# A change to a kernel

A Trainium2 kernel in Tile. Each change is traced through the code before it is run; then its result is given, and at the end why.

## The inputs

The reference program's inputs, by name, type and shape:

~~~text
L0_attn_x: float32 [4, 512, 128]
L0_attn_ln_g: float32 [128]
L0_attn_ln_b: float32 [128]
L0_attn_mh_g: float32 [8, 64]
L0_attn_mh_b: float32 [8, 64]
L0_attn_W_up_l: float32 [256, 128]
L0_attn_b_up_l: float32 [256]
L0_attn_W_up_r: float32 [512, 128]
L0_attn_b_up_r: float32 [512]
L0_attn_W_down: float32 [128, 512]
L0_attn_b_down: float32 [128]
L0_attn_conv_w: float32 [4]
L0_attn_conv_b: float32 []
L0_attn_W_skip: float32 [512, 256]
L0_attn_b_skip: float32 [512]
L0_attn_W_i: float32 [8, 256]
L0_attn_b_i: float32 [8]
L0_attn_W_f: float32 [8, 256]
L0_attn_b_f: float32 [8]
L0_attn_W_o: float32 [512, 256]
L0_attn_b_o: float32 [512]
L0_attn_W_q: float32 [512, 256]
L0_attn_b_q: float32 [512]
L0_attn_W_k: float32 [512, 256]
L0_attn_b_k: float32 [512]
L0_attn_W_v: float32 [512, 256]
L0_attn_b_v: float32 [512]
L0_ffn_w_router: float32 [128, 8]
L0_ffn_w1: float32 [8, 128, 512]
L0_ffn_b1: float32 [8, 512]
L0_ffn_w2: float32 [8, 512, 128]
L0_ffn_b2: float32 [8, 128]
~~~

## The kernel

This version passes the check below.

~~~python
from contextlib import ExitStack
import concourse.bass as bass
import concourse.tile as tile
from concourse import mybir
from concourse._compat import with_exitstack
F32 = mybir.dt.float32
F32R = mybir.dt.float32r
BF16 = mybir.dt.bfloat16
I32 = mybir.dt.int32
AF = mybir.ActivationFunctionType
ALU = mybir.AluOpType
AX = mybir.AxisListType
B, S, D = 4, 512, 128
P = 128
NT = S // P
E, F = 8, 512
NF = F // P
H, HD = 8, 64
HID = H * HD
NC = HID // P
UP = 2 * D
NU = UP // P
K = 4
CAP = 15.0
EPS_LN, EPS_IN = 1e-5, 1e-6
MAGIC = 0x5F3759DF
C_B1, C_B2, C_BUPL, C_BSH = 0, 32, 40, 42
C_BUPR, C_BQ, C_BK, C_BSKIP, C_MHG, C_MHB = 50, 54, 58, 62, 66, 70
C_LNG, C_LNB, C_N = 74, 75, 76
R_BV, R_BO, R_BD, R_CW, R_CB, R_N = 0, 512, 1024, 1152, 1156, 1157
W_Q, W_K, W_SKIP, W_V, W_O, W_N = 0, 512, 1024, 1536, 2048, 2560
K_ID, K_U, K_REV, K_TOK = 0, P, 2 * P, 2 * P + E
K_WR, K_COL = 2 * P + E + 16, 2 * P + 2 * E + 16
A_C, A_R, A_V, A_O, A_N = 0, 256, 768, 1280, 1792
X_Q, X_K, X_SKIP, X_G, X_N = 0, 512, 1024, 1536, 1576
GF = 32
G_ROW, G_LEN, G_BIG = 64, 3, 256.0
BANKS = {"mm": 2, "at": 2, "nm": 2, "fm": 2}
BUFS = {
    "wa": 4, "w12": 2, "hT": 10, "yea": 2, "stg": 6, "xl": 4, "xe": 2, "xTa": 2, "yg": 4,
    "hf": 4, "hh": 5, "hl": 5, "w": 4, "k": 2, "q": 2, "qt": 2, "u": 2, "kt": 2, "r": 2,
    "xn": 2, "xc": 2, "dh": 4, "an": 2, "kw": 2, "dn": 2, "st": 2, "hsm": 2, "hv": 2, "hy": 2,
    "ha": 2, "hna": 2, "hnb": 2, "rst": 2, "rmv": 2, "rna": 2, "rnb": 2,
}
GROUPS = {"a": (4, 128), "b": (12, 320)}
@with_exitstack
def kernel_body(ctx, tc, t, out):
    nc = tc.nc
    V, A, G, PE = nc.vector, nc.scalar, nc.gpsimd, nc.tensor
    const = ctx.enter_context(tc.tile_pool(name="const", bufs=1))
    wk = ctx.enter_context(tc.tile_pool(name="wk", bufs=1))
    ps = ctx.enter_context(tc.tile_pool(name="ps", bufs=1, space=bass.MemoryType.PSUM))
    count = [0]
    def nm(s):
        count[0] += 1
        return f"{s}_{count[0]}"
    def psum(shape, tag):
        return ps.tile(shape, F32, tag=tag, name=nm("p" + tag), bufs=BANKS[tag])
    def sb(shape, tag, dtype=F32):
        return wk.tile(shape, dtype, tag=tag, name=nm(tag), bufs=BUFS.get(tag, 1))
    sizes = {
        F32: B * NT * D + K_COL + C_N + P + P + 8 + 4 * (3 * NT + NT * E // 2) + NC * D + R_N + 2 + 2 * NT * 2 * (HD + 1) + 2 + 4 * NC,
        F32R: 2 * A_N + 2 * NU * X_N + H * P + NC * P + S,
    }
    stretch = {d: const.tile([P, n], d, name=f"held{k}") for k, (d, n) in enumerate(sizes.items())}
    used = dict.fromkeys(sizes, 0)
    def held(shape, name, dtype=F32):
        n = 1
        for k in shape[1:]:
            n *= k
        c = used[dtype]
        used[dtype] += n
        assert used[dtype] <= sizes[dtype]
        d = stretch[dtype][0 : shape[0], c : c + n]
        if len(shape) == 3:
            d = d.rearrange("p (a b) -> p a b", a=shape[1])
        return d
    def load(name, shape, src):
        d = held(shape, name)
        nc.sync.dma_start(out=d, in_=src)
        return d
    def f32(ap):
        return ap.bitcast(F32)
    xs = [held([P, NT, D], f"x{b}") for b in range(B)]
    def load_x(b):
        nc.sync.dma_start(out=xs[b], in_=t["x"][b].rearrange("(i p) d -> p i d", p=P))
    load_x(0)
    kst = held([P, K_COL + C_N], "kst")
    nc.sync.dma_start(out=kst, in_=t["kst"])
    ident = kst[:, K_ID : K_ID + P]
    wr = kst[:, K_WR : K_WR + E]
    col = kst[:, K_COL : K_COL + C_N]
    rev = kst[:, K_REV : K_REV + E]
    tok = {"a": kst[:, K_TOK : K_TOK + 4], "b": kst[:, K_TOK + 4 : K_TOK + 16]}
    zero = sb([P, 512], "zero")
    G.memset(zero, 0.0)
    ones = held([P, P], "ones")
    G.memset(ones, 1.0)
    ustr = held([P, P // 2], "ustr").bitcast(BF16)
    V.tensor_copy(ustr, kst[:, K_U : K_U + P])
    onesb = held([P, P // 2], "onesb").bitcast(BF16)
    V.tensor_copy(onesb, ones)
    over = held([P, 8], "over")
    n_over = [0]
    scr, ysc = {}, {}
    for g, (n, C) in GROUPS.items():
        scr[g] = tc.dram_tile([E * C + n * P, D], F32, name=f"scr_{g}")
        ysc[g] = tc.dram_tile([E * C, D], F32, name=f"ysc_{g}")
    before = {g: [] for g in GROUPS}
    def raw(ins):
        return getattr(ins, "ins", ins)
    def after(ins, other):
        tc.add_manual_dep(
            ins, other.name,
            mybir.DependencyInfo(mybir.DependencyClass.Sync, mybir.DependencyReason.DATA),
            reason="rows of a mixture",
        )
    def clear(g):
        for r in range(0, E * GROUPS[g][1], 512):
            ins = nc.sync.dma_start(
                out=scr[g][r : r + 512].rearrange("(p q) d -> p (q d)", p=P), in_=zero
            )
            before[g].append(raw(ins))
    def gather(R, tile, rows, n):
        ins = raw(nc.sync.dma_start(
            out=tile, in_=scr[R["g"]][rows : rows + n * P].rearrange("(e p) d -> p e d", p=P)
        ))
        if not R["read"]:
            before[R["g"]] = []
        R["read"].append(ins)
        before[R["g"]].append(ins)
        for other in R["mine"]:
            after(ins, other)
        return ins
    clear("a")
    def rsqrt(y, v, shape, tag):
        a, b = sb(shape, tag + "na"), sb(shape, tag + "nb")
        V.tensor_scalar(y.bitcast(I32), v.bitcast(I32), 1, None, ALU.logical_shift_right)
        V.tensor_scalar(y.bitcast(I32), y.bitcast(I32), -1, MAGIC, ALU.mult, ALU.add)
        for _ in range(3):
            V.tensor_tensor(a, y, y, ALU.mult)
            V.scalar_tensor_tensor(b, a, -0.5, v, ALU.mult, ALU.mult)
            V.scalar_tensor_tensor(y, b, 1.5, y, ALU.add, ALU.mult)
    def product(p, terms):
        n = len(terms) * 3
        k = 0
        for lh, ll, rh, rl in terms:
            for l, r in ((lh, rh), (lh, rl), (ll, rh)):
                PE.matmul(p, l, r, start=(k == 0), stop=(k == n - 1))
                k += 1
    def split(h, l, w, eng=None):
        A.copy(h, w)
        (eng or G).tensor_tensor(l, w, f32(h), ALU.subtract)
    def choose(lg, n, wgt, oh):
        wide = [P, n, E]
        lgs, eq = sb(wide, "clg"), sb(wide, "ceq")
        mx, sm = sb([P, n, 1], "cmx"), sb([P, n, 1], "csm")
        fi = sb([P, n, 1], "cfi")
        V.tensor_copy(lgs, lg)
        V.tensor_reduce(mx, lgs, AX.X, ALU.max)
        V.tensor_tensor(eq, lgs, mx.to_broadcast(wide), ALU.is_equal)
        V.tensor_tensor(eq, eq, rev.unsqueeze(1).to_broadcast(wide), ALU.mult)
        V.tensor_reduce(fi, eq, AX.X, ALU.max)
        V.tensor_tensor(oh, eq, fi.to_broadcast(wide), ALU.is_equal)
        V.tensor_tensor(lgs, lgs, mx.to_broadcast(wide), ALU.subtract)
        A.activation(lgs, lgs, AF.Exp)
        V.tensor_reduce(sm, lgs, AX.X, ALU.add)
        V.tensor_scalar(sm, sm, 2.0, None, ALU.mult)
        V.reciprocal(wgt, sm)
        return fi
    chosen = {
        g: held([P, n * E // 2], f"oh{g}").bitcast(BF16).rearrange("p (n e) -> p n e", e=E)
        for g, (n, _) in GROUPS.items()
    }
    spots = {
        f"{g}{k}": [held([P, NT], f"{x}{g}{k}") for x in ("si", "gi", "wgt")]
        for g, (n, _) in GROUPS.items() for k in range(n // NT)
    }
    def group(g):
        return {"g": g, "mine": [], "read": [], "seqs": []}
    def route(b, R, tag="fm"):
        g, k = R["g"], len(R["seqs"])
        C = GROUPS[g][1]
        n, id_ = NT, f"{g}{k}"
        st, mv = sb([P, n, 6], "rst"), sb([P, n, 2], "rmv")
        xl = sb([P, n, D], "xl")
        x = xs[b]
        for j in range(n):
            V.bn_stats(st[:, j, :], x[:, j, :])
            V.bn_aggr(mv[:, j, :], st[:, j, :])
        va, rs = sb([P, n], "rva"), sb([P, n], "rrs")
        V.tensor_scalar(va, mv[:, :, 1], EPS_LN, None, ALU.add)
        rsqrt(rs, va, [P, n], "r")
        for j in range(n):
            V.tensor_scalar(
                xl[:, j, :], x[:, j, :], mv[:, j, 0:1], rs[:, j : j + 1],
                ALU.subtract, ALU.mult,
            )
        yield
        tp = psum([P, n, P], tag)
        for j in range(n):
            PE.transpose(tp[:, j, :], xl[:, j, :], ident)
        xT = sb([P, n, P], "rxT")
        A.copy(xT, tp)
        lg = psum([P, n, E], tag)
        for j in range(n):
            PE.matmul(lg[:, j, :], xT[:, j, :], wr, start=True, stop=True)
        oh = chosen[g]
        now = oh[:, k * n : (k + 1) * n, :]
        si, gi, wgt = spots[id_]
        si, gi, wgt = si.bitcast(I32), gi.bitcast(I32), wgt.unsqueeze(2)
        fi = choose(lg, n, wgt, now)
        yield
        wide = [P, n, E]
        t8, rk = sb(wide, "rt8"), sb([P, n, 1], "rrk")
        rp = psum(wide, tag)
        PE.matmul(rp, ustr, now, start=True, stop=False, skip_group_check=True)
        for j in range((k + 1) * n - 1):
            i = max(0, j + 1 - k * n)
            PE.matmul(
                rp[:, i:, :], onesb, oh[:, j : j + 1, :].to_broadcast([P, n - i, E]),
                start=False, stop=(i == n - 1), skip_group_check=True,
            )
        V.tensor_tensor(t8, rp, now, ALU.mult)
        V.tensor_reduce(rk, t8, AX.X, ALU.add)
        ec, pg = sb([P, n, 1], "rec"), sb([P, 1], "rpg")
        d, pos = sb([P, n, 1], "rd"), sb([P, n, 1], "rpos")
        V.tensor_scalar(ec, fi, -float(C), float(E * C), ALU.mult, ALU.add)
        V.tensor_tensor(pos, ec, rk, ALU.add)
        V.tensor_tensor(d, tok[g][:, k * n : (k + 1) * n].unsqueeze(2), pos, ALU.subtract)
        V.scalar_tensor_tensor(d, rk, float(C), d, ALU.is_ge, ALU.mult)
        V.tensor_tensor(si.unsqueeze(2), pos, d, ALU.add)
        V.scalar_tensor_tensor(gi.unsqueeze(2), rk, float(C - 1), ec, ALU.min, ALU.add)
        o = n_over[0]
        n_over[0] += 1
        V.tensor_reduce(pg, rk.rearrange("p n o -> p (n o)"), AX.X, ALU.max)
        V.tensor_scalar(over[:, o : o + 1], pg, float(C), None, ALU.is_ge)
        R["seqs"].append((b, si, gi, wgt, xl))
    def scatter(R, k, js=range(NT)):
        _, si, _, _, xl = R["seqs"][k]
        for j in js:
            ins = G.indirect_dma_start(
                out=scr[R["g"]],
                out_offset=bass.IndirectOffsetOnAxis(ap=si[:, j : j + 1], axis=0),
                in_=xl[:, j, :], in_offset=None,
            )
            ins = raw(ins)
            for other in R["mine"]:
                tc.declare_no_dep(ins, other, reason="distinct rows")
            for other in before[R["g"]]:
                after(ins, other)
            R["mine"].append(ins)
    def w_of(e, tile):
        nc.sync.dma_start(out=tile, in_=t["w12"][e])
        return tile[:, 0:F], tile[:, F:].rearrange("p (c d) -> p c d", d=D)
    def bias1(e, c):
        return col[:, C_B1 + e * NF + c : C_B1 + e * NF + c + 1]
    def fetch_a(then=None):
        ws = []
        for e in range(E):
            if e == E // 2 and then is not None:
                then()
            ws.append(w_of(e, sb([P, 2 * F], "wa")))
        return ws
    def experts_a(R, tags, ws, then=None):
        g, C = "a", GROUPS["a"][1]
        turn = [0]
        def bank(shape):
            turn[0] += 1
            return psum(shape, tags[turn[0] % len(tags)])
        b2 = sb([P, E, D], "b2")
        xes = []
        for e0 in range(0, E, 4):
            xe = sb([P, 4, D], "xe")
            xes.append(xe)
            ins = gather(R, xe, e0 * C, 4)
        with tc.issue_after(ins):
            nc.sync.dma_start(out=b2, in_=t["b2"].partition_broadcast(P))
            if then is not None:
                then()
        for e0 in range(0, E, 4):
            xe = xes[e0 // 4]
            tp = bank([P, 4, P])
            for k in range(4):
                PE.transpose(tp[:, k, :], xe[:, k, :], ident)
            xT = sb([P, 4, P], "xTa")
            A.copy(xT, tp)
            ye = sb([P, 4, D], "yea")
            yp = bank([P, 4, D])
            for k in range(4):
                e = e0 + k
                w1e, w2e = ws[e]
                hT = [sb([P, C], "hT") for c in range(NF)]
                hp = bank([P, NF, C])
                for c in range(NF):
                    PE.matmul(
                        hp[:, c, :], w1e[:, c * P : (c + 1) * P], xT[:, k, :],
                        start=True, stop=True,
                    )
                for c in range(NF):
                    if c < 2:
                        A.activation(hT[c], hp[:, c, :], AF.Relu, bias=bias1(e, c))
                    else:
                        V.tensor_scalar(hT[c], hp[:, c, :], bias1(e, c), 0.0, ALU.add, ALU.max)
                for c in range(NF):
                    PE.matmul(
                        yp[:, k, :], hT[c], w2e[:, c, :], start=(c == 0), stop=(c == NF - 1)
                    )
            V.tensor_tensor(ye, yp, b2[:, e0 : e0 + 4, :], ALU.add)
            nc.scalar.dma_start(
                out=ysc[g][e0 * C : (e0 + 4) * C].rearrange("(e p) d -> p e d", p=P), in_=ye
            )
    def experts_b(R):
        g, C = "b", GROUPS["b"][1]
        n = 2 * C // P
        parts = ((0, 3), (3, n))
        xT, yT, hs = {}, {}, {}
        def enter(q):
            xe = sb([P, n, D], "xe")
            gather(R, xe, 2 * q * C, n)
            xh, xl = sb([P, 2 * C], "xTh", F32R), sb([P, 2 * C], "xTl", F32R)
            for s0, s1 in parts:
                tp = psum([P, s1 - s0, P], "fm")
                for s in range(s0, s1):
                    PE.transpose(tp[:, s - s0, :], xe[:, s, :], ident)
                f = slice(s0 * P, s1 * P)
                tpf = tp.rearrange("p s t -> p (s t)")
                A.copy(xh[:, f], tpf)
                V.tensor_tensor(xl[:, f], tpf, f32(xh[:, f]), ALU.subtract)
            xT[q] = xh, xl
            yT[q] = sb([P, 2 * C], "yT")
        def first(e):
            q, k = divmod(e, 2)
            f = slice(k * C, (k + 1) * C)
            xh, xl = xT[q]
            w = sb([P, 2 * F], "w12")
            nc.sync.dma_start(out=w, in_=t["w12"][e])
            w1h, w1l = sb([P, F], "w1h", F32R), sb([P, F], "w1l", F32R)
            w2h, w2l = sb([P, F], "w2h", F32R), sb([P, F], "w2l", F32R)
            split(w1h, w1l, w[:, 0:F])
            split(w2h, w2l, w[:, F:], V)
            hs[e] = []
            for c in range(NF):
                cc = slice(c * P, (c + 1) * P)
                hp = psum([P, C], "fm")
                product(hp, [(w1h[:, cc], w1l[:, cc], xh[:, f], xl[:, f])])
                hf = sb([P, C], "hf")
                A.activation(hf, hp, AF.Relu, bias=bias1(e, c))
                hh, hl = sb([P, C], "hh", F32R), sb([P, C], "hl", F32R)
                V.tensor_copy(hh, hf)
                (V, G)[c % 2].tensor_tensor(hl, hf, f32(hh), ALU.subtract)
                hs[e].append((w2h[:, cc], w2l[:, cc], hh, hl))
        def second(e):
            q, k = divmod(e, 2)
            yp = psum([P, C], "fm")
            product(yp, hs[e])
            A.activation(
                yT[q][:, k * C : (k + 1) * C], yp, AF.Identity,
                bias=col[:, C_B2 + e : C_B2 + e + 1],
            )
        def leave(q):
            rows = slice(2 * q * C, 2 * (q + 1) * C)
            ye = sb([P, n, D], "ye")
            for s0, s1 in parts:
                tp = psum([P, s1 - s0, P], "fm")
                for s in range(s0, s1):
                    PE.transpose(tp[:, s - s0, :], yT[q][:, s * P : (s + 1) * P], ident)
                V.tensor_copy(ye[:, s0:s1, :], tp)
            nc.sync.dma_start(out=ysc[g][rows].rearrange("(s p) d -> p s d", p=P), in_=ye)
        enter(0)
        first(0)
        for e in range(E):
            if e + 1 < E:
                if (e + 1) % 2 == 0:
                    enter((e + 1) // 2)
                first(e + 1)
            second(e)
            if e % 2 == 1:
                leave(e // 2)
    def combine(R, k, js=range(NT), store=False):
        b, _, gi, wgt, _ = R["seqs"][k]
        for j in js:
            x = xs[b][:, j, :]
            yg = sb([P, D], "yg")
            G.indirect_dma_start(
                out=yg, out_offset=None, in_=ysc[R["g"]],
                in_offset=bass.IndirectOffsetOnAxis(ap=gi[:, j : j + 1], axis=0),
            )
            V.scalar_tensor_tensor(x, yg, wgt[:, j, :], x, ALU.mult, ALU.add)
            if store:
                nc.sync.dma_start(out=out[b, j * P : (j + 1) * P], in_=x)
    wah, wal = held([P, A_N], "wah", F32R), held([P, A_N], "wal", F32R)
    wxh, wxl = held([P, NU, X_N], "wxh", F32R), held([P, NU, X_N], "wxl", F32R)
    wd = held([P, NC, D], "wd")
    row = held([P, R_N], "row")
    selc, psel = held([P, H, P], "selc", F32R), held([P, NC, P], "psel", F32R)
    pst = held([P, S], "pst", F32R)
    bgate = held([H, 2], "bgate")
    cst = [held([P, NT, 2 * (HD + 1)], f"cst{k}") for k in range(2)]
    hb = held([P, 2 + NC], "hb")
    bk8 = held([P, NC], "bk8")
    bsk = held([P, NC], "bsk")
    mg8 = held([P, NC], "mg8")
    staged = {}
    def load_weights():
        nc.sync.dma_start(out=row, in_=t["rows"].partition_broadcast(P))
        def fetch(name, src, n=512):
            staged[name] = sb([P, n], "stg")
            nc.sync.dma_start(out=staged[name], in_=src)
        staged["up"] = sb([P, K - 1 + 2 * UP], "up")
        nc.sync.dma_start(out=staged["up"], in_=t["w_up"])
        fetch("right", t["w_up_r"])
        for w0 in (W_V, W_O):
            for u in range(NU):
                fetch((w0, u), t["w_proj"][u, :, w0 : w0 + HID])
        fetch("gate", t["w_gate"], NU * (X_N - X_G))
        nc.sync.dma_start(out=bgate, in_=t["gbias"])
        for q in range(4):
            fetch(q, t["sels"][:, q * 512 : (q + 1) * 512])
        for w0 in (W_K, W_Q, W_SKIP):
            for u in range(NU):
                fetch((w0, u), t["w_proj"][u, :, w0 : w0 + HID])
        nc.sync.dma_start(out=wd, in_=t["w_down"].rearrange("p (c d) -> p c d", d=D))
    def derive_weights():
        V.tensor_scalar(bgate, bgate, 1.0 / CAP, None, ALU.mult)
        for k in range(2):
            G.memset(cst[k], 0.0)
            G.memset(cst[k][0:HD, 0, HD : HD + 1], 1.0)
            G.memset(cst[k][HD:P, 0, 2 * HD + 1 : 2 * HD + 2], 1.0)
        lng, lnb = col[:, C_LNG : C_LNG + 1], col[:, C_LNB : C_LNB + 1]
        wul = staged["up"][:, 0 : K - 1 + UP]
        nat = staged["up"][:, K - 1 + UP :].rearrange("p (u d) -> p u d", d=D)
        wc = sb([P, UP], "wc")
        bsh = col[:, C_BSH : C_BSH + NU * K].rearrange("p (u k) -> p u k", k=K)
        bc = sb([P, NU], "bc")
        for m in range(K):
            tap = row[:, R_CW + m : R_CW + m + 1]
            if m == 0:
                V.tensor_scalar(wc, wul[:, 0:UP], tap, None, ALU.mult)
                V.tensor_scalar(
                    bc, bsh[:, :, 0], tap, row[:, R_CB : R_CB + 1], ALU.mult, ALU.add
                )
            else:
                V.scalar_tensor_tensor(wc, wul[:, m : m + UP], tap, wc, ALU.mult, ALU.add)
                V.scalar_tensor_tensor(bc, bsh[:, :, m], tap, bc, ALU.mult, ALU.add)
        wur = staged["right"]
        bp = psum([P, NU + NC + NU, 1], "mm")
        for u in range(NU):
            PE.matmul(bp[:, u, :], wc[:, u * P : (u + 1) * P], lnb, start=True, stop=True)
        for c in range(NC):
            PE.matmul(
                bp[:, NU + c, :], wur[:, c * P : (c + 1) * P], lnb, start=True, stop=True
            )
        for u in range(NU):
            PE.matmul(
                bp[:, NU + NC + u, :], wul[:, K - 1 + u * P : K - 1 + (u + 1) * P], lnb,
                start=True, stop=True,
            )
        bl = sb([P, NU], "bl")
        V.tensor_tensor(hb[:, 0:NU], bp[:, 0:NU, 0], bc, ALU.add)
        V.tensor_tensor(
            hb[:, NU:], bp[:, NU : NU + NC, 0], col[:, C_BUPR : C_BUPR + NC], ALU.add
        )
        V.tensor_tensor(bl, bp[:, NU + NC :, 0], col[:, C_BUPL : C_BUPL + NU], ALU.add)
        V.tensor_scalar(bk8, col[:, C_BK : C_BK + NC], HD ** -0.5, None, ALU.mult)
        V.tensor_scalar(mg8, col[:, C_MHG : C_MHG + NC], HD ** 0.5, None, ALU.mult)
        V.tensor_tensor(
            bsk, col[:, C_BSKIP : C_BSKIP + NC], col[:, C_MHB : C_MHB + NC], ALU.add
        )
        V.tensor_scalar(wc, wc, lng, None, ALU.mult)
        split(wah[:, A_C : A_C + UP], wal[:, A_C : A_C + UP], wc)
        V.tensor_scalar(wur, wur, lng, None, ALU.mult)
        split(wah[:, A_R : A_R + HID], wal[:, A_R : A_R + HID], wur, V)
        bb = sb([P, NU, P], "bb")
        for u in range(NU):
            V.tensor_scalar(bb[:, u, :], ones, bl[:, u : u + 1], None, ALU.mult)
        for a0, w0, r0 in ((A_V, W_V, R_BV), (A_O, W_O, R_BO)):
            ws = [staged[w0, u] for u in range(NU)]
            pp, pb = psum([P, HID], "mm"), psum([P, HID], "mm")
            for u in range(NU):
                PE.matmul(pp, nat[:, u, :], ws[u], start=(u == 0), stop=(u == NU - 1))
            for u in range(NU):
                PE.matmul(pb, bb[:, u, :], ws[u], start=(u == 0), stop=(u == NU - 1))
            V.tensor_tensor(row[:, r0 : r0 + HID], pb, row[:, r0 : r0 + HID], ALU.add)
            w = sb([P, HID], "wf")
            A.activation(w, pp, AF.Copy, scale=lng)
            split(wah[:, a0 : a0 + HID], wal[:, a0 : a0 + HID], w)
        split(
            wxh[:, :, X_G:X_N], wxl[:, :, X_G:X_N],
            staged["gate"].rearrange("p (u c) -> p u c", u=NU),
        )
        for q, dst in enumerate((selc[:, 0:4, :], selc[:, 4:8, :], psel, pst)):
            V.tensor_copy(dst if q == 3 else dst.rearrange("p h t -> p (h t)"), staged[q])
        for x0, w0 in ((X_K, W_K), (X_Q, W_Q), (X_SKIP, W_SKIP)):
            for u in range(NU):
                w = staged[w0, u]
                if w0 == W_K:
                    V.tensor_scalar(w, w, HD ** -0.5, None, ALU.mult)
                split(
                    wxh[:, u, x0 : x0 + HID], wxl[:, u, x0 : x0 + HID], w, (G, V)[u]
                )
    seqs = [dict() for _ in range(B)]
    pairs = [dict() for _ in range(B * NC)]
    def norm(s):
        q, x = seqs[s], xs[s]
        st, mv = sb([P, NT, 6], "lst"), sb([P, NT, 2], "lmv")
        for i in range(NT):
            V.bn_stats(st[:, i, :], x[:, i, :])
            V.bn_aggr(mv[:, i, :], st[:, i, :])
        va, rs = sb([P, 2, NT], "lva"), sb([P, 2, NT], "lrs")
        V.tensor_scalar(va[:, 0, :], mv[:, :, 1], EPS_LN, None, ALU.add)
        V.tensor_scalar(
            va[:, 1, :], mv[:, :, 1], 1.0 + EPS_IN, EPS_LN * EPS_IN, ALU.mult, ALU.add
        )
        rsqrt(rs, va, [P, 2, NT], "l")
        xn = sb([P, NT, D], "xn")
        for i in range(NT):
            V.tensor_scalar(
                xn[:, i, :], x[:, i, :], mv[:, i, 0:1], rs[:, 1, i : i + 1],
                ALU.subtract, ALU.mult,
            )
        sc, bi = sb([P, NT, 1], "lsc"), sb([P, NT, 1], "lbi")
        V.scalar_tensor_tensor(
            bi, mv[:, :, 0:1], -1.0, rs[:, 0, :].unsqueeze(2), ALU.mult, ALU.mult
        )
        V.tensor_scalar(sc, rs[:, 0, :].unsqueeze(2), 1.0, None, ALU.add)
        for i in range(NT):
            A.activation(
                x[:, i, :], x[:, i, :], AF.Identity, bias=bi[:, i, :], scale=sc[:, i, :]
            )
        G.tensor_tensor(
            x, x, row[:, R_BD : R_BD + D].unsqueeze(1).to_broadcast([P, NT, D]), ALU.add
        )
        tp = psum([P, NT, P], "mm")
        for i in range(NT):
            PE.transpose(tp[:, i, :], xn[:, i, :], ident)
        q["nh"], q["nl"] = sb([P, S], "xnh", F32R), sb([P, S], "xnl", F32R)
        tpf = tp.rearrange("p i t -> p (i t)")
        A.copy(q["nh"], tpf)
        V.tensor_tensor(q["nl"], tpf, f32(q["nh"]), ALU.subtract)
    def conv(s):
        q = seqs[s]
        q["ch"], q["cl"] = sb([P, NU, S], "xch", F32R), sb([P, NU, S], "xcl", F32R)
        for u in range(NU):
            p = psum([P, S], "mm")
            w = slice(A_C + u * P, A_C + (u + 1) * P)
            product(p, [(wah[:, w], wal[:, w], q["nh"], q["nl"])])
            xc = sb([P, S], "xc")
            A.activation(xc, p, AF.Silu, bias=hb[:, u : u + 1])
            V.tensor_copy(q["ch"][:, u, :], xc)
            V.tensor_tensor(q["cl"][:, u, :], xc, f32(q["ch"][:, u, :]), ALU.subtract)
    def from_conv(p, q, c0, n):
        product(
            p,
            [
                (wxh[:, u, c0 : c0 + n], wxl[:, u, c0 : c0 + n], q["ch"][:, u, :], q["cl"][:, u, :])
                for u in range(NU)
            ],
        )
    def gates(s):
        q = seqs[s]
        p = psum([GF + H, S], "mm")
        from_conv(p, q, X_G, X_N - X_G)
        gi, gf, gs = sb([H, S], "gi"), sb([H, S], "gf"), sb([H, S], "gs")
        R = sb([H, NT, 1], "gR")
        A.activation(gi, p[0:H, :], AF.Tanh, bias=bgate[:, 0:1], scale=1.0 / CAP)
        A.activation(gf, p[GF : GF + H, :], AF.Tanh, bias=bgate[:, 1:2], scale=1.0 / CAP)
        V.tensor_tensor_scan(
            gs, ones[0:H, 0:1].to_broadcast([H, S]), gf, 0.0, ALU.mult, ALU.add
        )
        V.tensor_tensor(gi, gi, gs, ALU.subtract)
        V.tensor_tensor_scan(gf, gi, gi, 0.0, ALU.max, ALU.max)
        G.memset(R[:, 0, :], 0.0)
        V.tensor_copy(
            R[:, 1:NT, :], gf.rearrange("h (i t) -> h i t", t=P)[:, 0 : NT - 1, P - 1 : P]
        )
        gi3, gf3 = (g.rearrange("h (i t) -> h i t", t=P) for g in (gi, gf))
        gs3 = gs.rearrange("h (i t) -> h i t", t=P)
        V.tensor_tensor(gs3, R.to_broadcast([H, NT, P]), gf3, ALU.subtract)
        g2 = gf3[:, 0:3, :]
        V.tensor_tensor(
            g2, gi3[:, 0:3, :], R[:, 1:NT, :].to_broadcast([H, 3, P]), ALU.subtract
        )
        V.tensor_tensor(gi3, gi3, R.to_broadcast([H, NT, P]), ALU.subtract)
        m = pst
        V.tensor_copy(m[0:H, :], gs)
        V.tensor_tensor(m[GF : GF + H, :], gs, f32(m[0:H, :]), ALU.subtract)
        gt = psum([P, 7, H], "at")
        for i in range(NT):
            PE.transpose(gt[:, i, :], gi3[:, i, :], ident[0:H, 0:H])
        for i in range(3):
            PE.transpose(gt[:, NT + i, :], g2[:, i, :], ident[0:H, 0:H])
        q["an"], q["kw"] = sb([P, NT, H], "an"), sb([P, 3, H], "kw")
        A.activation(q["an"], gt[:, 0:NT, :], AF.Copy, scale=CAP)
        A.activation(q["kw"], gt[:, NT:, :], AF.Exp, scale=CAP)
    def values(s):
        q = seqs[s]
        q["va"] = sb([P, NT, H, HD + 1], "va")
        G.memset(q["va"][:, :, :, HD : HD + 1], 1.0)
        for i in range(NT):
            p = psum([P, HID], ("nm", "mm")[i % 2])
            r = slice(i * P, (i + 1) * P)
            w = slice(A_V, A_V + HID)
            product(p, [(q["nh"][:, r], q["nl"][:, r], wah[:, w], wal[:, w])])
            V.tensor_tensor(
                q["va"][:, i, :, 0:HD],
                p.rearrange("p (h d) -> p h d", d=HD),
                row[:, R_BV : R_BV + HID].rearrange("p (h d) -> p h d", d=HD),
                ALU.add,
            )
    def outgate(s):
        q = seqs[s]
        q["th"] = sb([P, NT, HID], "th")
        for i in range(NT):
            p = psum([P, HID], ("at", "mm")[i % 2])
            r = slice(i * P, (i + 1) * P)
            w = slice(A_O, A_O + HID)
            product(p, [(q["nh"][:, r], q["nl"][:, r], wah[:, w], wal[:, w])])
            V.tensor_tensor(q["th"][:, i, :], p, row[:, R_BO : R_BO + HID], ALU.add)
            A.activation(q["th"][:, i, :], q["th"][:, i, :], AF.Tanh, scale=0.5)
    turn = [0]
    def bank(j):
        turn[0] += 1
        return "fm" if 4 <= j < 11 and turn[0] % 2 else "at"
    def keys(j):
        s, c = divmod(j, NC)
        q, h = seqs[s], pairs[j]
        p = psum([P, S], "mm")
        from_conv(p, q, X_K + c * P, P)
        h["k"] = sb([P, S], "k")
        A.activation(h["k"], p, AF.Identity, bias=bk8[:, c : c + 1])
    def queries(j):
        s, c = divmod(j, NC)
        q, h = seqs[s], pairs[j]
        p = psum([P, S], "mm")
        from_conv(p, q, X_Q + c * P, P)
        h["q"] = sb([P, S], "q")
        A.activation(h["q"], p, AF.Identity, bias=col[:, C_BQ + c : C_BQ + c + 1])
    def decays(j):
        s, c = divmod(j, NC)
        q, h = seqs[s], pairs[j]
        h["w"] = []
        for k in range(2):
            p = psum([P, NT, P], bank(j))
            PE.matmul(
                p.rearrange("p i t -> p (i t)"), selc[:, 2 * c + k, :], pst, start=True, stop=True
            )
            w = sb([P, NT, P], "w")
            for i in range(NT):
                A.activation(
                    w[:, i, :], p[:, i, :], AF.Exp,
                    bias=q["an"][:, i, 2 * c + k : 2 * c + k + 1], scale=CAP,
                )
            G.affine_select(
                out=w, in_=w, pattern=[[0, NT], [1, P]], compare_op=ALU.is_ge,
                fill=0.0, base=0, channel_multiplier=-1,
            )
            h["w"].append(w)
    def carried(j):
        s, c = divmod(j, NC)
        q, h = seqs[s], pairs[j]
        p = psum([P, S], bank(j))
        PE.matmul(p, psel[:, c, :], pst, start=True, stop=True)
        h["E"] = sb([P, S], "E")
        A.activation(h["E"], p, AF.Exp, scale=CAP)
        h["qt"] = sb([P, S], "qt")
        G.tensor_tensor(h["qt"], h["q"], h["E"], ALU.mult)
        p = psum([P, 3, 2, HD], "mm")
        for i in range(3):
            PE.transpose(
                p[:, i].rearrange("p k d -> p (k d)"), h["k"][:, i * P : (i + 1) * P], ident
            )
        h["kt"] = sb([P, 3, 2, HD], "kt")
        V.tensor_tensor(
            h["kt"], p,
            q["kw"][:, :, 2 * c : 2 * c + 2].unsqueeze(3).to_broadcast([P, 3, 2, HD]),
            ALU.mult,
        )
    def states(j):
        s, c = divmod(j, NC)
        q, h = seqs[s], pairs[j]
        C = h["C"] = cst[j % 2]
        p = psum([P, 3, HD + 1], bank(j))
        for i in range(3):
            for k in range(2):
                PE.matmul(
                    p[k * HD : (k + 1) * HD, i, :], h["kt"][:, i, k, :],
                    q["va"][:, i, 2 * c + k, :], start=True, stop=True,
                )
        for i in range(3):
            for k in range(2):
                r, f = slice(k * HD, (k + 1) * HD), slice(k * (HD + 1), (k + 1) * (HD + 1))
                V.scalar_tensor_tensor(
                    C[r, i + 1, f], C[r, i, f], h["E"][r, (i + 1) * P - 1 : (i + 1) * P],
                    p[r, i, :], ALU.mult, ALU.add,
                )
    def scores(j):
        s, c = divmod(j, NC)
        h = pairs[j]
        for k in range(2):
            r = slice(k * HD, (k + 1) * HD)
            p = psum([P, NT, P], bank(j))
            for i in range(NT):
                f = slice(i * P, (i + 1) * P)
                PE.matmul(p[:, i, :], h["k"][r, f], h["q"][r, f], start=True, stop=True)
            V.tensor_tensor(h["w"][k], h["w"][k], p, ALU.mult)
    def mix(j):
        s, c = divmod(j, NC)
        q, h = seqs[s], pairs[j]
        u = h["u"] = sb([P, NT, 2, HD], "u")
        dn = sb([P, NT, 2], "dn")
        st = sb([P, NT, 2, 6], "st")
        for g in range(2):
            p = psum([P, 2, 2, HD + 1], "nm")
            for il in range(2):
                i = 2 * g + il
                PE.matmul(
                    p[:, il].rearrange("p k d -> p (k d)"), h["qt"][:, i * P : (i + 1) * P],
                    h["C"][:, i, :], start=(il == 0), stop=False, skip_group_check=True,
                )
                for k in range(2):
                    PE.matmul(
                        p[:, il, k, :], h["w"][k][:, i, :], q["va"][:, i, 2 * c + k, :],
                        start=False, stop=(il == 1 and k == 1), skip_group_check=True,
                    )
            V.tensor_scalar(
                dn[:, 2 * g : 2 * g + 2, :], p[:, :, :, HD], 1.0, (4.0 * EPS_IN * HD) ** 0.5,
                ALU.max, ALU.mult,
            )
            for il in range(2):
                i = 2 * g + il
                V.scalar_tensor_tensor(
                    u[:, i], q["th"][:, i, c * P : (c + 1) * P].rearrange("p (k d) -> p k d", d=HD),
                    1.0, p[:, il, :, 0:HD], ALU.add, ALU.mult,
                )
            for il in range(2):
                for k in range(2):
                    V.bn_stats(st[:, 2 * g + il, k, :], u[:, 2 * g + il, k, :])
        shape = [P, NT, 2]
        sm, v, y = sb(shape, "hsm"), sb(shape, "hv"), sb(shape, "hy")
        a, tt = sb(shape, "ha"), G.tensor_tensor
        tt(sm, st[:, :, :, 1], st[:, :, :, 4], ALU.add)
        tt(a, st[:, :, :, 1], st[:, :, :, 4], ALU.subtract)
        G.tensor_scalar(a, a, (HD / 4.0) ** 0.5, None, ALU.mult)
        tt(v, st[:, :, :, 2], st[:, :, :, 5], ALU.add)
        tt(a, a, a, ALU.mult)
        tt(dn, dn, dn, ALU.mult)
        tt(v, v, a, ALU.add)
        tt(v, v, dn, ALU.add)
        rsqrt(y, v, shape, "h")
        u8 = u.rearrange("p i k d -> p (i k) d")
        wide = [P, 2 * NT, HD]
        V.scalar_tensor_tensor(
            u8, sm.rearrange("p i k -> p (i k)").unsqueeze(2).to_broadcast(wide), -0.5, u8,
            ALU.mult, ALU.add,
        )
        tt(u8, u8, y.rearrange("p i k -> p (i k)").unsqueeze(2).to_broadcast(wide), ALU.mult)
    def rights(s):
        q = seqs[s]
        q["r"] = sb([P, NC, S], "r")
        for c in range(NC):
            p = psum([P, S], "mm")
            w = slice(A_R + c * P, A_R + (c + 1) * P)
            product(p, [(wah[:, w], wal[:, w], q["nh"], q["nl"])])
            A.activation(q["r"][:, c, :], p, AF.Silu, bias=hb[:, NU + c : NU + c + 1])
    def skips(j):
        s, c = divmod(j, NC)
        q, h = seqs[s], pairs[j]
        p = psum([P, S], "mm")
        from_conv(p, q, X_SKIP + c * P, P)
        h["sk"] = sb([P, S], "sk")
        A.activation(h["sk"], p, AF.Identity, bias=bsk[:, c : c + 1])
    def gated(j):
        s, c = divmod(j, NC)
        q, h = seqs[s], pairs[j]
        p = psum([P, NT, P], "mm")
        for i in range(NT):
            PE.transpose(p[:, i, :], h["u"][:, i].rearrange("p k d -> p (k d)"), ident)
        z = q["r"][:, c, :]
        V.scalar_tensor_tensor(
            h["sk"], p.rearrange("p i t -> p (i t)"), mg8[:, c : c + 1],
            h["sk"], ALU.mult, ALU.add,
        )
        G.tensor_tensor(z, h["sk"], z, ALU.mult)
    def down(s):
        q = seqs[s]
        p = psum([P, NT, D], "mm")
        for i in range(NT):
            for c in range(NC):
                PE.matmul(
                    p[:, i, :], q["r"][:, c, i * P : (i + 1) * P], wd[:, c, :],
                    start=(c == 0), stop=(c == NC - 1),
                )
        V.tensor_tensor(xs[s], p, xs[s], ALU.add)
    def block(hook=None):
        hook = hook or (lambda *at: None)
        norm(0)
        conv(0)
        hook(-1, "end")
        rights(0)
        values(0)
        outgate(0)
        gates(0)
        keys(0)
        queries(0)
        decays(0)
        carried(0)
        states(0)
        N = B * NC
        for j in range(N):
            s, c = divmod(j, NC)
            last = c == NC - 1
            scores(j)
            if not last:
                decays(j + 1)
            if c > 0:
                skips(j - 1)
            if not last:
                keys(j + 1)
            if c > 0:
                gated(j - 1)
            if not last:
                queries(j + 1)
            hook(j, "mid")
            mix(j)
            if last:
                skips(j)
                if s + 1 < B:
                    if s == 0:
                        hook(j, "norm")
                        norm(s + 1)
                    conv(s + 1)
                    rights(s + 1)
                    values(s + 1)
                    outgate(s + 1)
                    gates(s + 1)
                    keys(j + 1)
                    queries(j + 1)
                gated(j)
                down(s)
                hook(j, "down")
            if j + 1 < N:
                if last:
                    decays(j + 1)
                carried(j + 1)
                states(j + 1)
            hook(j, "end")
            if c == 1 and 0 < s < B - 1:
                norm(s + 1)
    def dense(b):
        st, mv = sb([P, NT, 6], "lst"), sb([P, NT, 2], "lmv")
        x, xl = xs[b], sb([P, NT, D], "xl")
        for i in range(NT):
            V.bn_stats(st[:, i, :], x[:, i, :])
            V.bn_aggr(mv[:, i, :], st[:, i, :])
        va, rs = sb([P, NT], "vaa"), sb([P, NT], "rsa")
        V.tensor_scalar(va, mv[:, :, 1], EPS_LN, None, ALU.add)
        rsqrt(rs, va, [P, NT], "ra")
        for i in range(NT):
            V.tensor_scalar(
                xl[:, i, :], x[:, i, :], mv[:, i, 0:1], rs[:, i : i + 1],
                ALU.subtract, ALU.mult,
            )
        tp = psum([P, NT, P], "mm")
        for i in range(NT):
            PE.transpose(tp[:, i, :], xl[:, i, :], ident)
        xT = sb([P, NT, P], "xT")
        A.copy(xT, tp)
        lg = psum([P, NT, E], "at")
        for i in range(NT):
            PE.matmul(lg[:, i, :], xT[:, i, :], wr, start=True, stop=True)
        oh = sb([P, NT, E], "ohd")
        wgt = sb([P, NT, 1], "dw")
        choose(lg, NT, wgt, oh)
        for e in range(E):
            w1e, w2e = w_of(e, sb([P, 2 * F], "w12"))
            b2 = sb([P, D], "yg")
            nc.sync.dma_start(out=b2, in_=t["b2"][e : e + 1].partition_broadcast(P))
            m = sb([P, NT, 1], "rrk")
            V.tensor_tensor(m, oh[:, :, e : e + 1], wgt, ALU.mult)
            yp = psum([P, NT, D], "nm")
            hT = [sb([P, S], "dh") for _ in range(NF)]
            for c in range(NF):
                hp = psum([P, S], "at")
                PE.matmul(
                    hp, w1e[:, c * P : (c + 1) * P], xT.rearrange("p i t -> p (i t)"),
                    start=True, stop=True,
                )
                A.activation(hT[c], hp, AF.Relu, bias=bias1(e, c))
            for i in range(NT):
                for c in range(NF):
                    PE.matmul(
                        yp[:, i, :], hT[c][:, i * P : (i + 1) * P], w2e[:, c, :],
                        start=(c == 0), stop=(c == NF - 1),
                    )
            ye = sb([P, NT, D], "dy")
            V.tensor_tensor(ye, yp, b2.unsqueeze(1).to_broadcast([P, NT, D]), ALU.add)
            for i in range(NT):
                V.scalar_tensor_tensor(
                    x[:, i, :], ye[:, i, :], m[:, i, :], x[:, i, :], ALU.mult, ALU.add
                )
    def run(steps):
        for _ in steps:
            pass
    ra, rb = group("a"), group("b")
    ws = fetch_a(lambda: [load_x(b) for b in range(1, B)])
    run(route(0, ra))
    scatter(ra, 0)
    for b in range(1, B):
        run(route(b, rb, "mm"))
    experts_a(ra, ("fm", "at", "nm"), ws, lambda: (clear("b"), load_weights()))
    for b in range(1, B):
        scatter(rb, b - 1)
    combine(ra, 0)
    derive_weights()
    r2, step = [], []
    def hook(j, at):
        s, c = divmod(j, NC)
        if at == "norm":
            combine(rb, 0)
        elif at == "down" and s < 3:
            if s == 0:
                r2.append(group("b"))
            step.append(route(s, r2[0], "mm" if s < 2 else "fm"))
            next(step[-1])
            if s == 2:
                run(step.pop())
        elif at == "mid" and c == 0 and step:
            next(step[-1])
        elif j < 0:
            experts_b(rb)
        elif at == "end":
            if c == 0 and step:
                run(step.pop())
            if s == 1:
                combine(rb, 1 + c // 2, (2 * (c % 2), 2 * (c % 2) + 1))
            if s == 3:
                if c < 2:
                    scatter(r2[0], 2, (2 * c, 2 * c + 1))
            elif s > 0:
                scatter(r2[0], s - 1, (c,))
    block(hook)
    ra = group("a")
    run(route(3, ra, "mm"))
    scatter(ra, 0)
    experts_b(r2[0])
    for k in range(3):
        combine(r2[0], k, store=True)
    experts_a(ra, ("at", "nm", "mm"), fetch_a())
    combine(ra, 0, store=True)
    ov = sb([P, 1], "ov")
    V.tensor_reduce(ov, over, AX.X, ALU.add)
    fp = psum([1, 1], "mm")
    PE.matmul(fp, ov, ones[:, 0:1], start=True, stop=True)
    flag = sb([1, 1], "flag", I32)
    V.tensor_copy(flag, fp)
    full = nc.values_load(flag[0:1, 0:1], min_val=0, max_val=4 * P)
    with tc.If(full != 0):
        for b in range(B):
            load_x(b)
            dense(b)
        block()
        for b in range(B):
            dense(b)
            nc.sync.dma_start(out=out[b].rearrange("(i p) d -> p i d", p=P), in_=xs[b])
def _layout(a):
    import numpy as np
    def f(name):
        return np.asarray(a["L0_attn_" + name])
    def chunks(v):
        return v.reshape(-1, P).T
    bl = np.concatenate([np.zeros(K - 1, np.float32), f("b_up_l")])
    shifted = np.stack([bl[m : m + UP] for m in range(K)], 1).reshape(NU, P, K)
    cols = np.concatenate(
        [
            chunks(np.asarray(a["L0_ffn_b1"])),
            chunks(np.asarray(a["L0_ffn_b2"])),
            chunks(f("b_up_l")),
            shifted.transpose(1, 0, 2).reshape(P, NU * K),
            chunks(f("b_up_r")),
            chunks(f("b_q")),
            chunks(f("b_k")),
            chunks(f("b_skip")),
            chunks(f("mh_g")),
            chunks(f("mh_b")),
            chunks(f("ln_g")),
            chunks(f("ln_b")),
        ],
        1,
    )
    rows = np.concatenate(
        [f("b_v"), f("b_o"), f("b_down"), f("conv_w"), f("conv_b").reshape(1)]
    )
    def by_chunk(v):
        return v.reshape(-1, P, v.shape[1]).transpose(1, 0, 2).reshape(P, -1)
    gate = np.zeros((UP, X_N - X_G), np.float32)
    gate[:, 0:H], gate[:, GF : GF + H] = f("W_i").T, f("W_f").T
    p = np.arange(P)
    sel = np.zeros((P, H, P), np.float32)
    psel = np.zeros((P, NC, P), np.float32)
    pst = np.zeros((P, S), np.float32)
    for h in range(H):
        for r in (h, GF + h):
            sel[r, h, :] = 1.0
            psel[r, h // 2, (h % 2) * HD : (h % 2 + 1) * HD] = 1.0
    for r in range(-(-P // G_LEN)):
        sel[G_ROW + r, :, :] = np.where(p // G_LEN > r, -G_BIG, 0.0)
        pst[G_ROW + r] = np.tile(p // G_LEN == r, NT)
    tok = [
        E * c + np.arange(n)[None, :] * P + p[:, None] for n, c in GROUPS.values()
    ]
    kst = np.concatenate(
        [
            np.eye(P), p[:, None] < p[None, :], np.tile(E - np.arange(E), (P, 1)), *tok,
            np.asarray(a["L0_ffn_w_router"]), cols,
        ],
        1,
        dtype=np.float32,
    )
    return {
        "x": f("x"),
        "rows": rows,
        "gbias": np.stack([f("b_i"), f("b_f")], 1),
        "b2": np.asarray(a["L0_ffn_b2"]),
        "w12": np.concatenate(
            [
                np.asarray(a["L0_ffn_w1"]),
                np.asarray(a["L0_ffn_w2"]).reshape(E, NF, P, D).transpose(0, 2, 1, 3).reshape(E, P, F),
            ],
            2,
        ),
        "w_up": np.concatenate(
            [np.zeros((P, K - 1), np.float32), f("W_up_l").T, by_chunk(f("W_up_l"))], 1
        ),
        "w_up_r": f("W_up_r").T,
        "w_proj": np.concatenate(
            [f(n).T for n in ("W_q", "W_k", "W_skip", "W_v", "W_o")], 1
        ).reshape(NU, P, W_N),
        "w_gate": by_chunk(gate),
        "w_down": by_chunk(f("W_down").T),
        "sels": np.concatenate([sel.reshape(P, H * P), psel.reshape(P, NC * P), pst], 1),
        "kst": kst,
    }
def kernel(**inputs):
    import numpy as _np
    import concourse.bacc as _bacc
    import concourse.tile as _tile
    from concourse import mybir as _mybir
    from concourse.bass_utils import run_bass_kernel_spmd as _run
    nc = _bacc.Bacc("TRN2", target_bir_lowering=False, num_devices=1)
    arrays, args = {}, {}
    for name, a in _layout(inputs).items():
        a = _np.ascontiguousarray(a)
        arrays[f"in_{name}_dram"] = a
        args[name] = nc.dram_tensor(
            f"in_{name}_dram", a.shape, _mybir.dt.from_np(a.dtype), kind="ExternalInput"
        ).ap()
    out = nc.dram_tensor(
        "out_0_dram", (B, S, D), _mybir.dt.from_np(_np.dtype("float32")), kind="ExternalOutput"
    ).ap()
    with _tile.TileContext(nc, auto_bufs=True, schedule_with_timeline_sim=True) as tc:
        kernel_body(tc, args, out)
    r = _run(nc, [arrays], core_ids=[0])
    return r.results[0]["out_0_dram"]
~~~

## The check

Each version is built for the chip and then run in the instruction-level simulator with its race detector on. The run must end, and the outputs must be finite and agree with the reference within bounds. A version can fail by a data race, a semaphore race, a deadlock, NaN or inf, wrong values, a read of memory that it has not written, or a refusal by the build. The simulator fills memory that was never written with NaN and refuses most reads of bytes that still belong to an earlier tile. Tile gives a tile its slot at its first write; tiles of one tag take their slots in the order in which the code first writes them, while other ready work may be reordered; a deadlock over slots is found when the kernel is built.

## Change 1, to the kernel above

~~~diff
--- before.py
+++ after.py
@@ -59,7 +59,7 @@
     def sb(shape, tag, dtype=F32):
         return wk.tile(shape, dtype, tag=tag, name=nm(tag), bufs=BUFS.get(tag, 1))
     sizes = {
-        F32: B * NT * D + K_COL + C_N + P + P + 8 + 4 * (3 * NT + NT * E // 2) + NC * D + R_N + 2 + 2 * NT * 2 * (HD + 1) + 2 + 4 * NC,
+        F32: B * NT * D + K_COL + C_N + P + P + 8 + 4 * (3 * NT + NT * E // 2) + NC * D + R_N + 2 + 2 * NT * (HD + 1) + 2 + 4 * NC,
         F32R: 2 * A_N + 2 * NU * X_N + H * P + NC * P + S,
     }
     stretch = {d: const.tile([P, n], d, name=f"held{k}") for k, (d, n) in enumerate(sizes.items())}
@@ -396,7 +396,7 @@
     selc, psel = held([P, H, P], "selc", F32R), held([P, NC, P], "psel", F32R)
     pst = held([P, S], "pst", F32R)
     bgate = held([H, 2], "bgate")
-    cst = [held([P, NT, 2 * (HD + 1)], f"cst{k}") for k in range(2)]
+    cst = [held([P, NT, HD + 1], f"cst{k}") for k in range(2)]
     hb = held([P, 2 + NC], "hb")
     bk8 = held([P, NC], "bk8")
     bsk = held([P, NC], "bsk")
@@ -425,8 +425,7 @@
         V.tensor_scalar(bgate, bgate, 1.0 / CAP, None, ALU.mult)
         for k in range(2):
             G.memset(cst[k], 0.0)
-            G.memset(cst[k][0:HD, 0, HD : HD + 1], 1.0)
-            G.memset(cst[k][HD:P, 0, 2 * HD + 1 : 2 * HD + 2], 1.0)
+            G.memset(cst[k][:, 0, HD : HD + 1], 1.0)
         lng, lnb = col[:, C_LNG : C_LNG + 1], col[:, C_LNB : C_LNB + 1]
         wul = staged["up"][:, 0 : K - 1 + UP]
         nat = staged["up"][:, K - 1 + UP :].rearrange("p (u d) -> p u d", d=D)
@@ -688,54 +687,51 @@
                     q["va"][:, i, 2 * c + k, :], start=True, stop=True,
                 )
         for i in range(3):
+            V.scalar_tensor_tensor(
+                C[:, i + 1, :], C[:, i, :], h["E"][:, (i + 1) * P - 1 : (i + 1) * P], p[:, i, :],
+                ALU.mult, ALU.add,
+            )
+    def scores(j):
+        h = pairs[j]
+        ps_ = [psum([P, NT, P], bank(j)) for _ in range(2)]
+        for i in range(NT):
+            f = slice(i * P, (i + 1) * P)
             for k in range(2):
-                r, f = slice(k * HD, (k + 1) * HD), slice(k * (HD + 1), (k + 1) * (HD + 1))
-                V.scalar_tensor_tensor(
-                    C[r, i + 1, f], C[r, i, f], h["E"][r, (i + 1) * P - 1 : (i + 1) * P],
-                    p[r, i, :], ALU.mult, ALU.add,
-                )
-    def scores(j):
-        s, c = divmod(j, NC)
-        h = pairs[j]
+                r = slice(k * HD, (k + 1) * HD)
+                PE.matmul(ps_[k][:, i, :], h["k"][r, f], h["q"][r, f], start=True, stop=True)
         for k in range(2):
-            r = slice(k * HD, (k + 1) * HD)
-            p = psum([P, NT, P], bank(j))
-            for i in range(NT):
-                f = slice(i * P, (i + 1) * P)
-                PE.matmul(p[:, i, :], h["k"][r, f], h["q"][r, f], start=True, stop=True)
-            V.tensor_tensor(h["w"][k], h["w"][k], p, ALU.mult)
+            V.tensor_tensor(h["w"][k], h["w"][k], ps_[k], ALU.mult)
     def mix(j):
         s, c = divmod(j, NC)
         q, h = seqs[s], pairs[j]
         u = h["u"] = sb([P, NT, 2, HD], "u")
         dn = sb([P, NT, 2], "dn")
         st = sb([P, NT, 2, 6], "st")
-        for g in range(2):
-            p = psum([P, 2, 2, HD + 1], "nm")
-            for il in range(2):
-                i = 2 * g + il
+        ps_ = [psum([P, NT, HD + 1], "nm") for _ in range(2)]
+        for i in range(NT):
+            for k in range(2):
+                r = slice(k * HD, (k + 1) * HD)
                 PE.matmul(
-                    p[:, il].rearrange("p k d -> p (k d)"), h["qt"][:, i * P : (i + 1) * P],
-                    h["C"][:, i, :], start=(il == 0), stop=False, skip_group_check=True,
+                    ps_[k][:, i, :], h["qt"][r, i * P : (i + 1) * P], h["C"][r, i, :],
+                    start=(i == 0), stop=False, skip_group_check=True,
                 )
-                for k in range(2):
-                    PE.matmul(
-                        p[:, il, k, :], h["w"][k][:, i, :], q["va"][:, i, 2 * c + k, :],
-                        start=False, stop=(il == 1 and k == 1), skip_group_check=True,
-                    )
+        for k in range(2):
+            p = ps_[k]
+            for i in range(NT):
+                PE.matmul(
+                    p[:, i, :], h["w"][k][:, i, :], q["va"][:, i, 2 * c + k, :],
+                    start=False, stop=(i == NT - 1), skip_group_check=True,
+                )
             V.tensor_scalar(
-                dn[:, 2 * g : 2 * g + 2, :], p[:, :, :, HD], 1.0, (4.0 * EPS_IN * HD) ** 0.5,
+                dn[:, :, k : k + 1], p[:, :, HD:], 1.0, (4.0 * EPS_IN * HD) ** 0.5,
                 ALU.max, ALU.mult,
             )
-            for il in range(2):
-                i = 2 * g + il
-                V.scalar_tensor_tensor(
-                    u[:, i], q["th"][:, i, c * P : (c + 1) * P].rearrange("p (k d) -> p k d", d=HD),
-                    1.0, p[:, il, :, 0:HD], ALU.add, ALU.mult,
-                )
-            for il in range(2):
-                for k in range(2):
-                    V.bn_stats(st[:, 2 * g + il, k, :], u[:, 2 * g + il, k, :])
+            f = slice(c * P + k * HD, c * P + (k + 1) * HD)
+            V.scalar_tensor_tensor(
+                u[:, :, k, :], q["th"][:, :, f], 1.0, p[:, :, 0:HD], ALU.add, ALU.mult
+            )
+            for i in range(NT):
+                V.bn_stats(st[:, i, k, :], u[:, i, k, :])
         shape = [P, NT, 2]
         sm, v, y = sb(shape, "hsm"), sb(shape, "hv"), sb(shape, "hy")
         a, tt = sb(shape, "ha"), G.tensor_tensor
~~~

### Trace

1. Hunks in order.
- `sizes[F32]`: the `cst` term goes from `2 * NT * 2 * (HD + 1)` to `2 * NT * (HD + 1)`.
- `cst`: each of the two states goes from [128, 4, 130] to [128, 4, 65]; the block-diagonal layout is dropped.
- `derive_weights`: two half-partition memsets become one on `cst[k][:, 0, 64:65]`.
- `states`: six half-partition updates become three over 128 partitions.
- `scores`: both PSUM tiles are declared first, tags from `bank(j)`; the matmuls alternate k inside i.
- `mix`: two "nm" tiles [128, 4, 65], one per head; the `qt` × `C` product is split into two 64-row matmuls; `dn`, `u`, `st` are written per head.

2. Does the held stretch still fit? `held` takes 4 × 65 = 260 floats per `cst`, 520 for both. The new term is 2 × 4 × 65 = 520. The old one was 1040 for 2 × 520. Demand and size both drop by 520, so `assert used[dtype] <= sizes[dtype]` holds as before. SBUF use shrinks.

3. Is the initial state the same? Before, head 0 had 1.0 at partitions 0-63, column 64, and head 1 at partitions 64-127, column 129, which is column 64 of its block. Now `G.memset(cst[k], 0.0)` clears everything and `cst[k][:, 0, HD : HD + 1]` sets column 64 on all 128 partitions. Partitions 0-63 serve head 0 and 64-127 head 1, which gives the same numbers. Both memsets write the same held bytes on GpSimd with the same partition-to-core mapping, and Tile tracks the pair. Chunk 0 is never rewritten: `states` writes only `C[:, i + 1, :]`, chunks 1 to 3.

4. `states`: is all of `p[:, i, :]` written before the wide read? The unchanged matmuls write `p[k * HD : (k + 1) * HD, i, :]` for k = 0, 1 and i = 0, 1, 2, so partitions 0-127, all 65 columns. Trip i = 0 reads `C[:, 0, :]`, `E[:, 127:128]`, `p[:, 0, :]` and writes `C[:, 1, :]`. Trip i = 1 uses `E[:, 255:256]`; trip i = 2 uses `E[:, 383:384]` and writes `C[:, 3, :]`. `h["E"]` is written on all partitions by `A.activation(h["E"], p, AF.Exp, scale=CAP)`, with `psel` giving head 2c to partitions 0-63 and head 2c+1 to 64-127. The operands are one SBUF tensor, one SBUF pointer scalar and one PSUM tensor, all starting at partition 0. Row by row this is the old recurrence.

5. `scores`: slots. `bank(j)` is still called twice per pair, so `turn` advances as before. For j < 4 and j ≥ 11 both tiles are "at", which has 2 slots; for 4 ≤ j < 11 one is "fm" and one "at". Can the second "at" tile wait on something that waits on it? For j = 0, the earlier "at" tiles are those of `decays(0)`, `carried(0)` and `states(0)`. Their readers are the Exp activations and the three state updates, all issued earlier and none dependent on `scores(0)`. The first tile gets its slot at (i = 0, k = 0) and the second at (0, 1). Both are released by `V.tensor_tensor(h["w"][k], h["w"][k], ps_[k], ALU.mult)`, which needs only these matmuls and `decays(j)`. The next "at" user, `decays(j + 1)`, waits for that release and takes `w` slots from a pool of 4. For j = 15 no `decays` follows. For j = 5, the "fm" tiles of `route(0, ..., "mm")` do not exist, since that route uses "mm". For j = 11, `route(2, ..., "fm")` runs to its end at "down", with `bank(11)` giving "at". No cycle forms.

6. `scores`: bank collisions. k = 0 reads `h["k"]` and `h["q"]` at partitions 0-63, k = 1 at 64-127, so the alternating matmuls are different row tiles. The Trainium skill, "PSUM — Partial Sum Buffer", states that different row tiles must not write one bank at the same time. Each tile is 4 × 128 × 4 = 2048 bytes, a full bank, and the two are live together in separate slots. Row tile 0 writes only `ps_[0]`, row tile 1 only `ps_[1]`. Each matmul has `start=True, stop=True` on its own 128 columns; clearing the bits leaves earlier data in place and nothing accumulates afterwards.

7. `mix`: size and flags. A tile is 4 × 65 × 4 = 1040 bytes, inside one 2 KiB bank; "nm" has 2 slots and both are taken. First loop for `ps_[0]`: i = 0 has `start=True`, writes columns 0-64 on 128 output partitions (lhsT `qt[0:64, 0:128]` is K = 64, M = 128) and clears the bits of the whole bank on all four quadrants. i = 1 writes columns 65-129 with `start=False` onto clear bits and overwrites; i = 3 does so at 195-259. `ps_[1]` gets its own `start=True` at i = 0, in the other bank, so it cannot clear the bits of `ps_[0]`. The second loop adds `w[k][:, i, :]` × `va[:, i, 2c + k, :]` onto bits now set. This is the single-`first_mm`, disjoint-columns idiom of the same page, and the simulator follows those bits.

8. `mix`: row tiles in one bank. `ps_[0]` is written by row tile 0-63 and later by 128-row matmuls; `ps_[1]` by 64-127 and later by 128-row matmuls. Could these overlap? The PE order ends the first loop with (3, 0), (3, 1), then the full matmuls on `ps_[0]`, then on `ps_[1]`. The Trainium skill, "TensorE: Matmul & The Clock Gate", states that matmuls start and end in program order. The two half tiles never share a bank, and a 128-row matmul occupies the row groups of the half tile before it rather than disjoint ones. Whether the race detector counts a change of tile size as two row tiles, the Trainium skill does not say. lhsT `qt[r, ...]` and rhs `C[r, i, :]` start at the same partition, 0 or 64, which is a legal tile position.

9. `mix`: values. The old product was the sum over 128 partitions of `qt` × block-diagonal `C`. For head k only partitions r carried non-zero entries. The new product contracts over r alone, giving the same sum. `dn[:, :, k : k + 1]` is [128, 4, 1] and so is `p[:, :, HD:]`. For c = 0, k = 1, `f` = 64:128; for c = 3, k = 1, 448:512, inside `th` of width 512. `u[:, :, k, :]`, `th[:, :, f]` and `p[:, :, 0:HD]` are all [128, 4, 64], each with two free dimensions, and one input is in PSUM. Over k = 0, 1 every element of `dn`, `u` and `st` is written before `tt(sm, ...)` and the rest read them.

10. `mix`: cross-engine access and slots. VectorE reads `ps_[0]` while PE writes `ps_[1]`, which is another bank. Earlier "nm" tiles come from `values` and the previous `mix`, whose VectorE readers do not depend on this `mix`. `C` of pair j is rewritten by `states(j + 2)` under Tile's tracking of `cst`. The conditional branch calls the same `block()` with chunk 0 of `cst` intact.

11. Weighing. Sizes agree, every read has a writer, the accumulation flags are right per bank, no slot cycle was found, and the arithmetic matches the old form. The riskiest new access is the alternating half-row matmul into PSUM in `mix`. It is closed by `ps_ = [psum([P, NT, HD + 1], "nm") for _ in range(2)]` together with `start=(i == 0)`, one bank per row tile. The residual risk is a bank conflict flagged between half-row and full-row writes. The forecast is a pass.

Verdict before the run: it passes the check (chance of passing: 85 in 100).

### Result

The version passed the check.

## Why change 1 passed

A near version failed with a data race:

~~~text
PsumBankConflict: PSUM bank conflict (core 0): PE WRITE(pnm_461_1684) and the earlier PE WRITE(pnm_461_1684) both use PSUM bank 3, partitions 0-31, and nothing orders them: the earlier instruction is PE instruction #480 and engine PE is only synchronized with PE instructions through #471. PSUM collision: two Tensor Engine matmuls from different row tiles (stationary operands at SBUF partitions 0 and 64, tiling mode 64x128) write the same PSUM bank quadrant (partitions 0-127 and 0-127) without ordering. The PE array runs different row tiles of one tiling mode concurrently; on trn2 this is NRT error 1004 (PSUM_COLLISION) at 4 or more fp32 columns per matmul and silently wrong sums at 1-2 colum [cut]
~~~

From that version to this one (the hunks that bear on the fault; one other is left out):

~~~diff
--- before.py
+++ after.py
@@ -708,32 +708,29 @@
         dn = sb([P, NT, 2], "dn")
         st = sb([P, NT, 2, 6], "st")
-        for g in range(2):
-            p = psum([P, 2, 2, HD + 1], "nm")
-            for il in range(2):
-                i = 2 * g + il
-                for k in range(2):
-                    r = slice(k * HD, (k + 1) * HD)
-                    PE.matmul(
-                        p[:, il, k, :], h["qt"][r, i * P : (i + 1) * P], h["C"][r, i, :],
-                        start=(il + k == 0), stop=False, skip_group_check=True,
-                    )
-                for k in range(2):
-                    PE.matmul(
-                        p[:, il, k, :], h["w"][k][:, i, :], q["va"][:, i, 2 * c + k, :],
-                        start=False, stop=(il == 1 and k == 1), skip_group_check=True,
-                    )
+        ps_ = [psum([P, NT, HD + 1], "nm") for _ in range(2)]
+        for i in range(NT):
+            for k in range(2):
+                r = slice(k * HD, (k + 1) * HD)
+                PE.matmul(
+                    ps_[k][:, i, :], h["qt"][r, i * P : (i + 1) * P], h["C"][r, i, :],
+                    start=(i == 0), stop=False, skip_group_check=True,
+                )
+        for k in range(2):
+            p = ps_[k]
+            for i in range(NT):
+                PE.matmul(
+                    p[:, i, :], h["w"][k][:, i, :], q["va"][:, i, 2 * c + k, :],
+                    start=False, stop=(i == NT - 1), skip_group_check=True,
+                )
             V.tensor_scalar(
-                dn[:, 2 * g : 2 * g + 2, :], p[:, :, :, HD], 1.0, (4.0 * EPS_IN * HD) ** 0.5,
+                dn[:, :, k : k + 1], p[:, :, HD:], 1.0, (4.0 * EPS_IN * HD) ** 0.5,
                 ALU.max, ALU.mult,
             )
-            for il in range(2):
-                i = 2 * g + il
-                V.scalar_tensor_tensor(
-                    u[:, i], q["th"][:, i, c * P : (c + 1) * P].rearrange("p (k d) -> p k d", d=HD),
-                    1.0, p[:, il, :, 0:HD], ALU.add, ALU.mult,
-                )
-            for il in range(2):
-                for k in range(2):
-                    V.bn_stats(st[:, 2 * g + il, k, :], u[:, 2 * g + il, k, :])
+            f = slice(c * P + k * HD, c * P + (k + 1) * HD)
+            V.scalar_tensor_tensor(
+                u[:, :, k, :], q["th"][:, :, f], 1.0, p[:, :, 0:HD], ALU.add, ALU.mult
+            )
+            for i in range(NT):
+                V.bn_stats(st[:, i, k, :], u[:, i, k, :])
         shape = [P, NT, 2]
         sm, v, y = sb(shape, "hsm"), sb(shape, "hv"), sb(shape, "hy")
~~~

The exposed place is the `qt` × `C` product in `mix`. With `cst` cut to 65 columns it becomes two 64-row matmuls, their stationary operands `h["qt"][r, ...]` starting at partitions 0 and 64. The deciding rule stands in both the message and the Trainium skill, "PSUM — Partial Sum Buffer": different row tiles of one tiling mode must not write one bank quadrant unordered, even at disjoint columns.

The near version kept `p = psum([P, 2, 2, HD + 1], "nm")` and wrote `p[:, il, k, :]` for both k, at 65 columns each. The message names `pnm_461_1684` twice, bank 3, partitions 0 and 64 and mode 64x128, with instruction #480 beyond the synchronized #471. It quotes no line, but these are the only 64-row matmuls into an "nm" tile, so the pair is one k = 0 write and one k = 1 write; the message does not show which `il`. The original kernel used the same tile safely, because one 128-row matmul against the block-diagonal `C` wrote both heads.

The passing version declares `ps_ = [psum([P, NT, HD + 1], "nm") for _ in range(2)]`: two live tiles of 1040 bytes per partition, in separate banks, `ps_[k]` taking only row tile k among the 64-row matmuls. `start=(i == 0)` clears each bank's bits once, before the accumulation. The chip is not run.

The trace in hindsight. Steps 7 and 8 decided it: one bank per half tile, one `start` per bank. Step 5 is false in "the earlier "at" tiles are those of `decays(0)`, `carried(0)` and `states(0)`": `experts_a`, `outgate(0)` and `gates(0)` also take "at". It is false in "The next "at" user, `decays(j + 1)`" for j = 3, 7, 11, where `outgate(s + 1)` comes first. Step 10's "come from `values` and the previous `mix`" omits the first `experts_a` and, for the `block()` of the conditional branch, the second `experts_a` and `dense`. None of these alters the finding. Step 8 guessed that 128-row writes after 64-row writes are safe; the PSUM page's measurement and the message both say "of one tiling mode". The pass settles that doubt for the simulator only.

To carry over. When a 128-row matmul is split into 64-row matmuls whose operands start at partitions 0 and 64 and whose outputs share a partition quadrant, check that each half writes its own live PSUM tile or that a wait or an explicit drain orders them; disjoint columns of one bank and program order on PE do not separate them. Then recount `start` for each bank.
